# A change to a kernel

A Trainium2 kernel in raw Bass. Each change is traced through the code before it is run; then its result is given, and at the end why.

## The inputs

The reference program's inputs, by name, type and shape:

~~~text
L0_attn_a_x: float32 [4, 512, 128]
L0_attn_a_W: float32 [400, 128]
L0_attn_b_Wi: float32 [128, 128]
L0_attn_b_Wf: float32 [128, 128]
L0_attn_b_Wg: float32 [128, 128]
L0_attn_b_conv_i: float32 [128, 4]
L0_attn_b_conv_f: float32 [128, 4]
L0_attn_b_g_norm_weight: float32 [128]
L0_attn_b_Wo: float32 [128, 128]
L0_ffn_gate_w: float32 [8, 128]
L0_ffn_expert_bias: float32 [8]
L0_ffn_w1: float32 [8, 128, 352]
L0_ffn_w2: float32 [8, 352, 128]
L0_ffn_w3: float32 [8, 128, 352]
~~~

## The kernel

This version passes the check below. Parts that the changes do not touch are left out, as marked.

~~~python
from contextlib import ExitStack
import concourse.bass as bass
from concourse import mybir
F32 = mybir.dt.float32
BF16 = mybir.dt.bfloat16
I32 = mybir.dt.int32
U32 = mybir.dt.uint32
ALU = mybir.AluOpType
ACT = mybir.ActivationFunctionType
AX = mybir.AxisListType
ADD, SUB, MUL = ALU.add, ALU.subtract, ALU.mult
P = 128
B, T, C = 4, 512, 128
NT = B * T // P
TB = T // P
H, HS = 16, 8
VW = HS + 1
GH = 4
NG = H // GH
GROUPS = B * NG
NE, HID = 8, 352
# ... lines 22 to 27 left out
ROWS, OUTS = 12, 8
# ... lines 29 to 50 left out
def build(nc, x, W, Wi, Wf, Wg, conv_i, conv_f, gnw, Wo, gate_w, ebias, w1, w2, w3, out):
# ... lines 52 to 54 left out
    parts_d = nc.dram_tensor("parts", [2, 2, H, 5, HS, T], BF16, kind="Internal").ap()
    gates_d = nc.dram_tensor("gates", [B, 2, 3, H, T], BF16, kind="Internal").ap()
    yr_d = [nc.dram_tensor(f"token_out{m}", [(HT * TOPK + JOBS) * P, C], F32, kind="Internal").ap() for m in range(4)]
    with ExitStack() as ctx:
        def sb(name, shape, dt=F32):
            return ctx.enter_context(nc.sbuf_tensor(name, shape, dt))
        def sem(name):
            return ctx.enter_context(nc.semaphore(name))
        ps = ctx.enter_context(nc.psum_tensor("ps", [P, 8, 512], F32))
        ident = sb("ident", [P, P])
# ... lines 65 to 81 left out
        WT = sb("WT", [P, 3 * C + H])
        gwT = sb("gwT", [P, NE])
        xt = sb("xt", [P, NT, C])
        xh = sb("xh", [P, NT, C])
        xT = sb("xT", [P, NT * P])
# ... lines 87 to 90 left out
        lnr = sb("lnr", [P, NT])
        mneg = sb("mneg", [P, NT])
        shift = sb("shift", [P, NT])
        s_const = sem("s_const")
        s_x = [sem(f"s_x{b}") for b in range(B)]
# ... lines 96 to 98 left out
        s_act = sem("s_act")
        s_pool = sem("s_pool")
        s_var = sem("s_var")
# ... lines 102 to 107 stand in the diff
        count = {"dve": 0, "act": 0, "pool": 0}
        own = {"dve": (nc.vector, s_dve), "act": (nc.scalar, s_act), "pool": (nc.gpsimd, s_pool)}
        def link(ins, who="dve"):
            count[who] += 1
            engine, done = own[who]
            ins.then_inc(done, 1)
            engine.wait_ge(done, count[who])
# ... lines 115 to 117 left out
        def norm_number(n, b):
            return b if n == 0 else B + NORMS.index((n, b))
        def norm_turn(n, b):
            return norm_number(n, b) + 1
        def batch(b):
# ... lines 123 to 128 stand in the diff
        def norm_sums(n, b):
            v = nc.vector
            if n == 0:
# ... lines 132 to 138 left out
            for i in range(TB * b, TB * b + TB):
                ins = v.bn_stats(st6[:, i, :], xt[:, i, :])
            link(ins)
        def norm_moments(n, b):
            v = nc.vector
# ... lines 144 to 150 stand in the diff
            g = nc.gpsimd
            g.wait_ge(s_var, norm_turn(n, b))
            ins = g.tensor_tensor(lnr[:, batch(b)], lnv[:, batch(b)], mhalf[:, 0:TB], ALU.pow)
            if by_scalar(n, b):
                link(ins, who="pool")
                ins = g.tensor_tensor(shift[:, batch(b)], mneg[:, batch(b)], lnr[:, batch(b)], MUL)
            ins.then_inc(s_std, 1)
        def norm_apply(n, b):
            v = nc.vector
            if n:
                v.wait_ge(s_xTp, norm_number(n - 1, b) + 1)
# ... lines 162 to 167 stand in the diff
            a.wait_ge(s_std, norm_turn(1, b))
            for i in range(TB * b + 2 * k, TB * b + 2 * k + 2):
                a.activation(xh[:, i, :], xt[:, i, :], ACT.Identity, bias=shift[:, i:i + 1], scale=lnr[:, i:i + 1]).then_inc(s_nact, 1)
        def turn_tensor(n, b, bank):
# ... lines 172 to 179 stand in the diff
        def turn_scalar(n, b, bank):
            a = nc.scalar
            a.wait_ge(s_xTp, norm_number(n, b) + 1)
            stored = {1: hf_of(b), 2: 1 + hf_of(b), 3: 1 + hf_of(b)}.get(n, 0)
            if stored:
                a.wait_ge(s_xs, 32 * stored)
            a.activation(xT[:, 512 * b:512 * b + 512], ps[:, bank, :], ACT.Copy).then_inc(s_xT, 1)
        def hf_of(b):
            return b // 2
        L8 = sb("L8", [P, HT, NE])
        V8 = sb("V8", [P, HT, NE])
        Q8 = sb("Q8", [P, HT, NE])
        oh = sb("oh", [P, TOPK, HT, NE])
# ... lines 193 to 220 left out
        qk = room[:, 0:2 * B * T].rearrange("p (n b t) -> p n b t", n=2, b=B)
        gk = room[0:3 * H, 2 * B * T:3 * B * T].bitcast(BF16).rearrange("r (b n t) -> r b n t", b=B, n=2)
        w13 = room[:, 0:NE * 2 * HID].rearrange("p (e m h) -> p e m h", e=NE, m=2)
        room2 = sb("room2", [P, 2 * 3 * T])
        part = room2[:, :].bitcast(BF16).rearrange("p (a n k t) -> p a n k t", a=2, n=2, k=3)
        rest = sb("rest", [P, 2, T])
        inlane = rest[:, :, :].rearrange("p n t -> p (n t)").bitcast(BF16).rearrange("p (r l) -> p r l", r=TOPK * HT)
        tiled = sb("tiled", [P, ROWS * C])
        rows = tiled[:, :].rearrange("p (n c) -> p n c", n=ROWS)
# ... lines 230 to 235 left out
        def key_rows_pool(odd):
            g = nc.gpsimd
            if not odd:
                g.wait_ge(s_std, B)
                link(g.memset(tiled[0:96, 4 * C:12 * C], 0.0), who="pool")
                g.memset(tiled[96:99, 4 * C:12 * C].bitcast(BF16), 1.0).then_inc(s_ones, 1)
# ... lines 242 to 244 left out
            g.wait_ge(s_vzp, B)
# ... lines 246 to 260 left out
        mx = asb("mx", [P, B, 2])
# ... lines 262 to 264 left out
        fs = asb("fs", [P, B])
# ... lines 266 to 282 left out
        G3 = turned3[:, 0:9 * TB * H // 2].bitcast(BF16).rearrange("p (b i k h) -> p b i k h", b=3, i=TB, k=3)
        tmp = asb("tmp", [P, 3, GH, VW])
        YS = asb("YS", [P, TB, H, VW])
        rn = asb("rn", [P, TB, H])
        s_wT = sem("s_wT")
        s_wTc = sem("s_wTc")
        s_qkp = sem("s_qkp")
        s_qk = sem("s_qk")
        s_vzp = sem("s_vzp")
        s_vz = sem("s_vz")
        s_l = sem("s_l")
        s_lg = sem("s_lg")
        s_gp = sem("s_gp")
        s_gt = sem("s_gt")
# ... lines 297 to 303 stand in the diff
        s_most = sem("s_most")
# ... lines 305 to 310 stand in the diff
        s_gstore = sem("s_gstore")
        s_early = sem("s_early")
        s_ones = sem("s_ones")
        s_z = sem("s_z")
        s_stack = [sem("s_stack0"), sem("s_stack1")]
        s_fill = sem("s_fill")
# ... lines 317 to 329 left out
        BK_S, BK_D, BK_OFF, BK_DIA, BK_T = 0, 4, 5, 6, 7
# ... lines 331 to 339 left out
        def unit_of(b):
            return 0 if b == 0 else 1
# ... lines 342 to 352 stand in the diff
            sp.dma_start(ebt[:, :], ebias.partition_broadcast(P)).then_inc(s_eb, 16)
        def fill_sync():
            sp = nc.sync
            sp.wait_ge(s_const, 4)
            for t in (QS, KS):
                rows96 = t[72:96].rearrange("p s h t -> p (s h t)").bitcast(F32).rearrange("p (n c) -> p n c", c=C)
                sp.dma_start(rows96, bc(zeros[0:24, :].unsqueeze(1), [24, rows96.shape[1], C])).then_inc(s_fill, 16)
            wide = KS[96:102].rearrange("p s h t -> p (s h t)").bitcast(F32).rearrange("p (n c) -> p n c", c=C)
            sp.dma_start(wide, bc(zeros[0:6, :].unsqueeze(1), [6, wide.shape[1], C])).then_inc(s_fill, 16)
            gates = QS[96:102].rearrange("p s h (n c) -> p (s h n) c", c=P)
            sp.dma_start(gates, bc(onesb[0:6, :].unsqueeze(1), [6, gates.shape[1], P])).then_inc(s_fill, 16)
        def keys_sync(G):
# ... lines 365 to 367 left out
            else:
                sp.wait_ge(s_D, GH * (G - 1))
            if G % 2 == 0:
                heads = slice(GH * (G % NG), GH * (G % NG) + GH)
                to = tiled[99:102, 4 * C:12 * C].bitcast(BF16).rearrange("k (r t) -> k r t", r=GH)
                sp.dma_start(to, gates_d[b, 1, :, heads, :]).then_inc(s_keys[0], 16)
                return
            for r in range(GH):
                sp.dma_start(gate_keys(G, r, slice(99, 102)), gates_d[b, 1, :, GH * (G % NG) + r, :]).then_inc(s_keys[1], 16)
# ... lines 377 to 380 left out
        def gates_store_sync(b):
            sp = nc.sync
# ... lines 383 to 389 stand in the diff
        def rows_of_sync(b, slot, which, first, n, done):
            sp = nc.sync
            src = parts_d[b % 2, which, first:first + n]
            at = first % 8
            for k in range(3):
                to = (QS, KS)[which][24 * k:24 * k + 24, slot, at:at + n, :]
                pieces = src[:, 0:3] if which == 0 else src[:, k:k + 3]
# ... lines 397 to 421 stand in the diff
            keys_sync(0)
            rows_of_sync(0, 0, 1, GH, GH, s_stack[0])
            rows_of_sync(0, 0, 0, GH, GH, s_stack[0])
            keys_sync(1)
# ... lines 426 to 439 stand in the diff
            rows_of_sync(b, slot, 0, 8 * half, 8, s_stack[slot])
            rows_of_sync(b, slot, 1, 8 * half, 8, s_stack[slot])
# ... lines 442 to 448 left out
        def const_pool():
# ... lines 450 to 455 left out
            part1(ident, 0.0)
            triangle(ident, ALU.not_equal, 1.0, 0, [[-1, P]], 1)
            part1(tri, 1.0)
            triangle(tri, ALU.is_ge, 0.0, 0, [[1, P]], -1)
            g.memset(zeros[:, :], 0.0).then_inc(s_const, 1)
            g.memset(onesb[:, :], 1.0).then_inc(s_const, 1)
# ... lines 462 to 474 stand in the diff
            g.iota(iom8[:, :], [[1, NE]], base=-8, channel_multiplier=0, allow_small_or_imprecise_dtypes=True).then_inc(s_const, 1)
            g.iota(iojob[:, :], [[1, JOBS]], base=0, channel_multiplier=0, allow_small_or_imprecise_dtypes=True).then_inc(s_const, 1)
# ... lines 477 to 486 left out
        def bound_turn_tensor(u):
            pe = nc.tensor
            bs = BOUND_UNITS[u]
            n = 2 * len(bs)
# ... lines 491 to 496 stand in the diff
            n = 2 * len(BOUND_UNITS[u])
            pe.wait_ge(s_most, u + 1)
            pe.matmul(ps[:, BK_M, P:P + n], ones[0:n, :], mostd[0:n, u, 0:n], start=True, stop=True).then_inc(s_mxa, 1)
        def unread_tensor(n):
            pe = nc.tensor
            pe.wait_ge(s_const, 1)
            for _ in range(n):
                pe.matmul(ps[:, 6, 3 * P:4 * P], ident[:, :], ident[:, :], start=True, stop=True)
        def weights_tensor():
            pe = nc.tensor
            pe.wait_ge(s_const, 1)
            pe.wait_ge(s_w, 48)
            for n in range(3):
                pe.transpose(ps[:, 7, P * n:P * n + P], Wrows[:, n, :], ident[:, :])
            pe.transpose(ps[:, 7, 3 * P:3 * P + H], Wgr[:, :], ident[0:H, 0:H])
            pe.transpose(ps[:, 7, 3 * P + H:3 * P + H + NE], gwr[:, :], ident[0:NE, 0:NE]).then_inc(s_wT, 1)
        def turn_first_tensor(b):
            if b >= 2:
                nc.tensor.wait_ge(s_xT, b - 1)
            turn_tensor(0, b, b % 2)
        def queries_keys_tensor(b):
            pe = nc.tensor
            pe.wait_ge(s_xT, b + 1)
            if b == 0:
                pe.wait_ge(s_wTc, 2)
# ... lines 522 to 537 stand in the diff
            pe.wait_ge(s_lg, u + 1)
            pe.wait_ge(s_const, 5)
            if u:
                pe.wait_ge(s_gt, 1)
            t, n = unit_tiles(u), TB * H * len(GATE_UNITS[u])
            for o, m in ((0, tri), (n, ones)):
                ins = pe.matmul(ps[:, 6, o:o + n], m[:, :], lg[:, t, :].rearrange("p t h -> p (t h)"), start=True, stop=True)
            ins.then_inc(s_gp, 1)
        def gate_turn_tensor(b):
# ... lines 547 to 549 left out
            pe.wait_ge(s_const, 8)
            if b == 0:
# ... lines 552 to 580 stand in the diff
                ins = a.activation(va[:, i:i + 2, :, 0:HS], src.rearrange("p n (h d) -> p n h d", h=H), ACT.Copy)
            ins.then_inc(s_vz, 1)
        def gates_scalar(u):
# ... lines 584 to 587 left out
            link(a.activation(az[:, t], az[:, t], ACT.Exp, scale=-1.0), who="act")
# ... lines 589 to 595 left out
        def gate_logs_vector(u):
            v = nc.vector
            t = unit_tiles(u)
            v.wait_ge(s_l, u + 1)
            v.scalar_tensor_tensor(lg[:, t], z[:, t], 0.0, az[:, t], ALU.min, SUB).then_inc(s_lg, 1)
        def gate_totals_vector(u):
            v = nc.vector
            bs, nb = unit_batches(u), len(GATE_UNITS[u])
            n = TB * H * nb
            v.wait_ge(s_gp, u + 1)
            own, whole = (ps[:, 6, o:o + n].rearrange("p (b t h) -> p b t h", b=nb, t=TB) for o in (0, n))
            v.tensor_copy(Gt[:, bs, 0, :], own[:, :, 0])
            link(v.tensor_copy(Ct[:, bs, 1, :], whole[:, :, 0]))
            for i in range(2, TB):
                link(v.tensor_tensor(Ct[:, bs, i, :], Ct[:, bs, i - 1, :], whole[:, :, i - 1], ADD))
            v.tensor_tensor(Gt[:, bs, 1:TB, :], Ct[:, bs, 1:TB, :], own[:, :, 1:TB], ADD).then_inc(s_gt, 1)
            v.wait_ge(s_gt, u + 1)
        def gate_parts_vector(u):
            v = nc.vector
            t, bs, nb = unit_tiles(u), unit_batches(u), len(GATE_UNITS[u])
            if u:
                v.wait_ge(s_gTp, 1)
# ... lines 618 to 620 left out
            link(v.tensor_tensor(left, Gt[:, bs], parts[:, :, :, 0, :], SUB))
            link(v.tensor_copy(parts[:, :, :, 1, :], left))
            v.tensor_tensor(parts[:, :, :, 2, :], left, parts[:, :, :, 1, :], SUB).then_inc(s_g3, 1)
        def gate_differences_vector(u):
            v = nc.vector
            bs, nb = unit_batches(u), len(GATE_UNITS[u])
            n = 0
            for i in range(1, TB):
# ... lines 629 to 645 stand in the diff
            v.wait_ge(s_mxt, u + 1)
            link(v.tensor_reduce(most[0:n, u:u + 1], ps[0:n, BK_M, 0:P], AX.X, ALU.max))
            v.tensor_scalar(mostd[0:n, u, 0:n], ident[0:n, 0:n], most[0:n, u:u + 1], None, MUL).then_inc(s_most, 1)
        def bound_scale_vector(u):
# ... lines 650 to 653 left out
            own, both = fs[:, first:last], mxa[:, first:last, :]
            link(v.tensor_scalar(both.rearrange("p b n -> p (b n)"), ps[:, BK_M, P:P + n], 1e-8, None, MUL))
            link(v.tensor_tensor(own, both[:, :, 0], both[:, :, 1], MUL))
            link(v.tensor_scalar(own, own, 1e-20, 1e30, ALU.max, ALU.min))
# ... lines 658 to 667 stand in the diff
                    v.wait_ge(s_part, done + step)
                if step == 0 and n == 1:
                    ins = v.tensor_copy(pt[:, 1, 0, :], qk[:, 1, b, :])
                elif step == 0:
                    ins = v.tensor_scalar(pt[:, 0, 0, :], qk[:, 0, b, :], scale, None, MUL)
                elif step == 1 and n == 1:
                    ins = v.tensor_tensor(rest[:, 1, :], qk[:, 1, b, :], pt[:, 1, 0, :], SUB)
                elif step == 1:
                    ins = v.scalar_tensor_tensor(rest[:, 0, :], qk[:, 0, b, :], scale, pt[:, 0, 0, :], MUL, SUB)
                elif step == 2:
                    ins = v.tensor_copy(pt[:, n, 1, :], rest[:, n, :])
                else:
                    ins = v.tensor_tensor(pt[:, n, 2, :], rest[:, n, :], pt[:, n, 1, :], SUB)
                ins.then_inc(s_part, 1)
# ... lines 682 to 688 stand in the diff
                if n == 0:
                    ins = v.scalar_tensor_tensor(rest[:, 0, :], qk[:, 0, b, :], fs[:, b:b + 1], pt[:, 0, 0, :], MUL, SUB)
                else:
                    ins = v.tensor_tensor(rest[:, 1, :], qk[:, 1, b, :], pt[:, 1, 0, :], SUB)
                ins.then_inc(s_part, 1)
            else:
                v.wait_ge(s_part, done + 6)
                v.tensor_tensor(pt[:, n, 2, :], rest[:, n, :], pt[:, n, 1, :], SUB).then_inc(s_part, 1)
        def parts_scalar(b, step):
# ... lines 698 to 708 stand in the diff
            else:
                a.activation(part[:, b % 2, 1, 0, :], qk[:, 1, b, :], ACT.Copy).then_inc(s_part, 1)
        def decayed_pool(b, n):
# ... lines 712 to 718 left out
            g.tensor_tensor(vp[:, b % 2, n, :, :], va[:, TB * b + j, :, :],
                            bc(dec[:, b, n, :].unsqueeze(2), [P, H, VW]), MUL).then_inc(s_vp, 1)
# ... lines 721 to 726 left out
        FRONT = {'totals': 1, 'parts': 2, 'rows': {3: 1, 4: 2, 5: 3}, 'differences': 6, 'clear': {1: 5, 3: 6},
# ... lines 728 to 738 left out
        for U in range(PAIRS * GROUPS):
# ... lines 740 to 748 left out
        def bank_t_released(what):
# ... lines 750 to 752 left out
            elif kind == "turn":
                pe.wait_ge(s_xT, norm_number(*what[1:]) + 1)
# ... lines 755 to 762 left out
        def scores_tensor(G, p):
# ... lines 764 to 768 left out
            if p == 0 and G == 0:
                pe.wait_ge(s_early, 16 * 7)
            elif p == 0 and (half == 0 or G == 1):
                pe.wait_ge(s_stack[slot], stacked(n))
            if p == 0:
                if G < 2:
                    pe.wait_ge(s_ones, G + 1)
                pe.wait_ge(s_keys[G % 2], 16 * (GH if G % 2 else 1) * (G // 2 + 1))
            if U >= 2:
                pe.wait_ge(s_A, U - 1)
            for u in (2 * p, 2 * p + 1):
                kind, r = PLAN[u]
                bank = ps[:, BK_S + 2 * (U % 2) + u % 2, :]
# ... lines 782 to 795 left out
            for r in heads_of(p):
                hh = GH * G + r
                if hh == 0:
                    pe.wait_ge(s_vz, B)
                turn = bank_t_turns.index(("head", hh)) if diff_banks[hh] == BK_T else -1
                if turn == 0:
                    pe.wait_ge(s_fs, len(BOUND_UNITS))
# ... lines 803 to 828 left out
        def diagonal_sums_tensor(G):
            pe = nc.tensor
            b, g = divmod(G, NG)
            pe.wait_ge(s_PD, GH * (G + 1))
# ... lines 833 to 838 left out
        def turn_sums_tensor(G):
            pe = nc.tensor
            pe.wait_ge(s_O, G + 1)
            for k in range(7):
                bank, at = (BK_OFF, P * k) if k < 3 else (BK_DIA, P * (k - 3))
                ins = pe.transpose(ps[:, bank, at:at + P], OT[:, k, :], ident[:, :])
            ins.then_inc(s_OT, 1)
        def heads_tensor():
            pe = nc.tensor
            pe.wait_ge(s_fill, 64)
# ... lines 849 to 858 left out
                    gate_turn_tensor(FRONT['rows'][U])
# ... lines 860 to 866 left out
        def heads_vector():
            v = nc.vector
            for U in range(LAST):
                if U < PAIRS * GROUPS:
# ... lines 871 to 873 left out
                    bank = BK_S + 2 * (U % 2)
                    v.tensor_scalar(A[:, U % 3, :].bitcast(I32), ps[:, bank:bank + 2, :].rearrange("p k t -> p (k t)").bitcast(I32),
# ... lines 876 to 878 left out
                if U == FRONT['totals'] - 1:
                    gate_logs_vector(1)
                if U == FRONT['totals']:
# ... lines 882 to 889 stand in the diff
                    for n in range(2):
                        bound_vector(FRONT['bounds'][U], n)
                if U == FRONT['most']:
                    bound_most_vector(2)
                if U == FRONT['scale']:
                    bound_scale_vector(2)
                if U in FRONT['clear']:
                    if U == 1:
                        v.wait_ge(s_vz, B)
                    v.memset(ps[:, FRONT['clear'][U], :], 0.0).then_inc(s_zb, 1)
                if 0 < b < B - 1 and k in PARTS_VECTOR:
                    parts_vector(b + 1, PARTS_VECTOR[k])
                if 0 < b < B and k in AT_NORMAL:
# ... lines 903 to 907 left out
        def combine_vector(G):
# ... lines 909 to 913 left out
            v.tensor_tensor(tmp[:], far[:, 0:3], bc(rowf[:, b, 1:TB, hs].unsqueeze(3), [P, 3, GH, VW]), MUL).then_inc(s_Y, 1)
            link(v.tensor_copy(YS[:, 0, hs, :], near[:, 0]))
            v.wait_ge(s_Y, 2 * G + 1)
            v.tensor_tensor(YS[:, 1:TB, hs, :], near[:, 1:4], tmp[:], ADD).then_inc(s_Y, 1)
# ... lines 918 to 921 left out
        def normal_vector(b, n):
# ... lines 923 to 927 left out
            if n == 2:
                xb = xt[:, TB * b:TB * b + TB, :].rearrange("p t (h d) -> p t h d", h=H)
                v.tensor_tensor(xb, xb, YS[:, :, :, 0:HS], ADD).then_inc(s_xa, 1)
                v.wait_ge(s_xa, b + 1)
        def square_scalar(G, p):
# ... lines 933 to 935 left out
            if p == 0 and G % NG == 0:
                a.wait_ge(s_fs, bound_unit(G // NG) + 1)
# ... lines 938 to 948 left out
        def take_sums_scalar(G):
# ... lines 950 to 953 left out
            a.activation(OT[:, :, :].rearrange("p k t -> p (k t)"), ps[:, BK_OFF:BK_DIA + 1, :].rearrange("p k t -> p (k t)")[:, P:1024],
                         ACT.Copy).then_inc(s_O, 1)
        def heads_scalar():
            a = nc.scalar
            for U in range(LAST):
                prepare_heads_scalar(U, True)
                if U < PAIRS * GROUPS:
                    G, p = divmod(U, PAIRS)
                    for r in heads_of(p):
# ... lines 963 to 968 stand in the diff
                    parts_scalar(b + 1, PARTS_SCALAR[k])
                at(U, AT_TAKE, take_sums_scalar)
# ... lines 971 to 973 left out
        def heads_pool():
            g = nc.gpsimd
            for G in range(GROUPS):
                for r in range(GH):
                    u = PLAN.index(("diag", r))
                    hh = GH * G + r
# ... lines 980 to 982 left out
                    g.tensor_tensor(w, w, E[:, hh % 4, :], MUL).then_inc(s_PD, 1)
# ... lines 984 to 1053 left out
        BK_A, BK_B, BK_R, BK_Y, BK_F, BK_I, BK_X = 0, 1, 3, 4, 5, 6, 7
# ... lines 1055 to 1082 left out
        def bank_x_tensor(*which):
            if which in bank_t_turns:
                bank_t_released(bank_t_turns[bank_t_turns.index(which) - 1])
            else:
                bank_t_released(X_USES[X_USES.index(which) - 1])
        def turn_x_tensor(n, b):
            bank_x_tensor("turn", n, b)
# ... lines 1090 to 1097 stand in the diff
                sp.dma_start(w2s[0:hw, :, k, :], w2[:, h0:h0 + hw, :].rearrange("e p c -> p e c")).then_inc(s_ww, 16)
        def prepare_tensor(m, stage):
            pe = nc.tensor
            n, hf = 1 + 2 * (m // 2), m % 2
            if stage == "logits":
                pe.wait_ge(s_xT, norm_number(n, 2 * hf + 1) + 1)
                bank_x_tensor("logits", m)
                for i in range(HT):
                    ii = HT * hf + i
                    ins = pe.matmul(ps[:, BK_X, NE * i:NE * i + NE], xT[:, P * ii:P * ii + P], gwT[:, :], start=True, stop=True)
# ... lines 1108 to 1123 left out
        def prepare_scalar(m, stage):
# ... lines 1125 to 1128 left out
            if stage == "high":
                a.wait_ge(s_eq, m + 1)
                a.activation(injobid[:, :, 0, :], injob[:], ACT.Copy, scale=idhi[:, 0:1]).then_inc(s_in, 1)
# ... lines 1132 to 1139 left out
        def prepare_vector(m, stage):
# ... lines 1141 to 1148 left out
            if stage == "softmax":
# ... lines 1150 to 1155 left out
                v.tensor_tensor(L8[:], lgt, e8(m1[:, :]), SUB).then_inc(s_rd, 1)
# ... lines 1157 to 1162 left out
            for k in range(TOPK):
# ... lines 1164 to 1172 left out
                else:
                    v.tensor_tensor(chosen[:], oh[:, 0], oh[:, 1], ADD).then_inc(s_M, 1)
            if stage == "weigh":
                link(v.tensor_tensor(Q16[:], oh[:], both(L8[:]), MUL))
                v.tensor_reduce(wts[:], Q16[:], AX.X, ADD).then_inc(s_wts, 1)
                v.wait_ge(s_wts, m + 1)
            if stage == "slots":
# ... lines 1180 to 1191 left out
                v.tensor_tensor(base[:], rank, cumE[:].rearrange("p e t -> p t e"), ADD).then_inc(s_rk, 1)
# ... lines 1193 to 1200 left out
            if stage == "spread2":
# ... lines 1202 to 1205 left out
                v.tensor_tensor(injobid[:, :, 1, :], injob[:], bc(idlo[:].rearrange("p k t -> p (k t)").unsqueeze(2), wide), MUL).then_inc(s_in, 1)
# ... lines 1207 to 1256 left out
        def prepare_heads_pool(hh):
            if hh in ROOTS_IN_HEADS:
                norm_root(1, ROOTS_IN_HEADS[hh])
# ... lines 1260 to 1267 left out
        def gather_pool(J):
            g = nc.gpsimd
            m, s = divmod(J, JOBS)
            if s == 0:
# ... lines 1272 to 1278 stand in the diff
                                 bass.IndirectOffsetOnAxis(ap=id_in[:, m % 2, s:s + 1], axis=0)).then_inc(s_row[J % ROWS], 16)
        def return_pool(J):
            g = nc.gpsimd
# ... lines 1282 to 1295 left out
        def add_vector(layer, b):
# ... lines 1297 to 1300 left out
            v.tensor_tensor(xt[:, batch(b), :], xt[:, batch(b), :], y[:, :, 0, :], ADD).then_inc(s_xm, 1)
# ... lines 1302 to 1321 left out
        def turn_scalar_step(m, t):
# ... lines 1323 to 1330 left out
            a.activation(turned[:, n % 2, c0:c1, :].rearrange("p c l -> p (c l)"), ps[:, BK_R, P * c0:P * c1], ACT.Copy).then_inc(s_t, 1)
# ... lines 1332 to 1363 left out
        def job_tensor(J):
            pe = nc.tensor
            m, s = divmod(J, JOBS)
            if J == 0:
                pe.wait_ge(s_ww, 16 * 5)
                pe.wait_ge(s_A, PAIRS * GROUPS)
                pe.wait_ge(s_E, GROUPS * GH)
# ... lines 1371 to 1416 left out
        def take_out_scalar(J):
# ... lines 1418 to 1421 left out
            a.activation(ysb[:, J % OUTS, :], ps[:, BK_Y, 0:P], ACT.Copy).then_inc(s_y, 1)
# ... lines 1423 to 1471 left out
        def mix_vector(J):
# ... lines 1473 to 1478 left out
            v.tensor_tensor(hid[:, J % 2, 0:HID], silu[:, J % 2, :], ps[:, BK_B + J % 2, 0:HID], MUL).then_inc(s_hid, 1)
        def job_vector(J):
            v = nc.vector
            m, s = divmod(J, JOBS)
            if J == 0:
                v.wait_ge(s_D, GROUPS * GH)
# ... lines 1485 to 1538 left out
        def rec_sync():
            sp = nc.sync
            sp.wait_ge(s_S, PAIRS * GROUPS)
            sp.wait_ge(s_D, GROUPS * GH)
# ... lines 1543 to 1548 left out
        def norm_weight_vector():
            v = nc.vector
            v.wait_ge(s_wh, 16 * 7)
            v.tensor_scalar(gnh[:, :], gn[:, :], -0.5, None, MUL).then_inc(s_gnh, 1)
        def project_tensor(b):
            pe = nc.tensor
            pe.wait_ge(s_xT, norm_number(2, b) + 1)
            if b == 0:
                pe.wait_ge(s_wh, 16 * 7)
            for k, bank in enumerate((BK_F, BK_I)):
# ... lines 1559 to 1562 left out
                pe.matmul(ps[:, bank, :], win[:, k, :], xT[:, T * b:T * b + T], start=True, stop=True).then_inc(s_raw, 1)
            bank_x_tensor("gate", b)
            pe.matmul(ps[:, BK_X, :], win[:, 2, :], xT[:, T * b:T * b + T], start=True, stop=True).then_inc(s_raw, 1)
        def taps_scalar(b):
# ... lines 1567 to 1572 left out
            for k, (bank, to) in enumerate(((BK_F, fg), (BK_I, ui))):
                a.wait_ge(s_raw, 3 * b + k + 1)
                a.activation(to[:, b % 2, :], ps[:, bank, :], ACT.Copy, scale=cw[:, k, CONV_K - 1:CONV_K]).then_inc(s_tap, 1)
            a.wait_ge(s_raw, 3 * b + 3)
            a.activation(sg[:, b % 2, :], ps[:, BK_X, :], ACT.Silu).then_inc(s_sg, 1)
        def conv_vector(b, k):
            v = nc.vector
            bank, to, done = ((BK_F, fg, s_cf), (BK_I, ui, s_ci))[k]
# ... lines 1581 to 1586 left out
            ins.then_inc(done, 1)
        def tanh_scalar(b):
            a = nc.scalar
            a.wait_ge(s_cf, b + 1)
            a.activation(th[:, b % 2, :], fg[:, b % 2, :], ACT.Tanh, scale=0.5).then_inc(s_th, 1)
# ... lines 1592 to 1595 left out
        def gate_vector(b):
            v = nc.vector
            v.wait_ge(s_th, b + 1)
            v.tensor_scalar(fg[:, b % 2, :], th[:, b % 2, :], 0.5, 0.5, MUL, ADD).then_inc(s_fg, 1)
        def recur_vector(b):
# ... lines 1601 to 1603 left out
            v.scalar_tensor_tensor(ui[:, b % 2, :], th[:, b % 2, :], 1.0, si[:, b % 2, :], SUB, MUL).then_inc(s_u, 1)
# ... lines 1605 to 1607 left out
            v.tensor_tensor_scan(rec[:, b % 2, :], fg[:, b % 2, :], ui[:, b % 2, :], 0.0, MUL, ADD).then_inc(s_rec, 1)
# ... lines 1609 to 1614 left out
            v.scalar_tensor_tensor(og[:, b % 2, :], rec[:, b % 2, :], gnh[:, 0:1], sg[:, b % 2, :], MUL, MUL).then_inc(s_og, 1)
        def squares_scalar(b):
# ... lines 1617 to 1620 left out
            a.activation(osq[:, b % 2, :], rec[:, b % 2, :], ACT.Square, scale=0.5).then_inc(s_sq, 1)
# ... lines 1622 to 1635 left out
        def means_vector(b):
            v = nc.vector
            v.wait_ge(s_ho, b + 1)
            v.tensor_scalar(msq[:, b, :], ps[:, BK_X, 0:TB], 1.0 / C, LN_EPS, MUL, ADD).then_inc(s_ms, 1)
# ... lines 1640 to 1643 left out
        def output_vector(b):
            v = nc.vector
            v.wait_ge(s_rt, b + 1)
            for t in range(TB):
                i = TB * b + t
                v.scalar_tensor_tensor(xt[:, i, :], ps[:, out_bank(b), P * t:P * t + P], rms[:, b, t:t + 1], xt[:, i, :], MUL, ADD).then_inc(s_xr, 1)
# ... lines 1650 to 1679 left out
        def _(sp):
# ... lines 1681 to 1696 left out
            for b in range(B):
                back_sync(1, b)
                if b % 2:
                    for b2 in (b - 1, b):
                        sp.wait_ge(s_xm, B + b2 + 1)
                        sp.dma_start(out_rows[:, batch(b2), :], xt[:, batch(b2), :]).then_inc(s_out, 16)
            sp.wait_ge(s_out, 16 * B)
        @block.gpsimd
        def _(g):
            const_pool()
            heads_pool()
            for J in range(GROUPS * GH - FIRST_FETCH, ROWS):
                gather_pool(J)
# ... lines 1710 to 1724 stand in the diff
            values_scalar(3)
            gates_scalar(1)
            heads_scalar()
            for J in range(len(TAIL), ALL):
# ... lines 1729 to 1755 stand in the diff
            values_tensor(3)
            heads_tensor()
# ... lines 1758 to 1760 left out
        def _(v):
            norm_stats(0, 0)
# ... lines 1763 to 1784 stand in the diff
            first_parts_vector(1, 1)
            bound_scale_vector(1)
            first_parts_vector(1, 0)
# ... lines 1788 to 1810 left out
~~~

## The check

Each version is built for the chip and then run in the instruction-level simulator with its race detector on. The run must end, and the outputs must be finite and agree with the reference within bounds. A version can fail by a data race, a semaphore race, a deadlock, NaN or inf, wrong values, a read of memory that it has not written, or a refusal by the build. The simulator fills memory that was never written with NaN and refuses most reads of bytes that still belong to an earlier tile.

## Change 1, to the kernel above

~~~diff
--- before.py
+++ after.py
@@ -102,6 +102,7 @@
         s_std = sem("s_std")
         s_norm = sem("s_norm")
         s_nact = sem("s_nact")
+        s_npool = sem("s_npool")
         s_xTp = sem("s_xTp")
         s_xT = sem("s_xT")
         s_out = sem("s_out")
@@ -123,6 +124,8 @@
             return slice(TB * b, TB * b + TB)
         def by_scalar(n, b):
             return n == 1 and b < 3
+        def by_pool(n, b):
+            return n == 0 and b > 0
         def norm_stats(n, b):
             norm_sums(n, b)
             norm_moments(n, b)
@@ -144,7 +147,7 @@
             for i in range(TB * b, TB * b + TB):
                 ins = v.bn_aggr(mv[:, i, :], st6[:, i, :])
             link(ins)
-            if by_scalar(n, b):
+            if by_scalar(n, b) or by_pool(n, b):
                 link(v.tensor_scalar(mneg[:, batch(b)], mv[:, batch(b), 0], -1.0, None, MUL))
             v.tensor_scalar(lnv[:, batch(b)], mv[:, batch(b), 1], LN_EPS, None, ADD).then_inc(s_var, 1)
         def norm_root(n, b):
@@ -162,6 +165,11 @@
             v.wait_ge(s_std, norm_turn(n, b))
             for i in range(TB * b, TB * b + TB):
                 v.tensor_scalar(xh[:, i, :], xt[:, i, :], mv[:, i, 0:1], lnr[:, i:i + 1], SUB, MUL).then_inc(s_norm, 1)
+        def norm_pool(b):
+            g = nc.gpsimd
+            g.wait_ge(s_std, norm_turn(0, b))
+            for i in range(TB * b, TB * b + TB):
+                g.tensor_scalar(xh[:, i, :], xt[:, i, :], mneg[:, i:i + 1], lnr[:, i:i + 1], ADD, MUL).then_inc(s_npool, 1)
         def norm_scalar(b, k):
             a = nc.scalar
             a.wait_ge(s_xTp, norm_number(0, b) + 1)
@@ -172,8 +180,10 @@
             pe = nc.tensor
             if by_scalar(n, b):
                 pe.wait_ge(s_nact, TB * (b + 1))
+            elif by_pool(n, b):
+                pe.wait_ge(s_npool, TB * b)
             else:
-                pe.wait_ge(s_norm, TB * (norm_number(n, b) + 1 - (0 if n == 0 else 3)))
+                pe.wait_ge(s_norm, TB * (norm_number(n, b) + 1 - (0 if n == 0 else 6)))
             for k in range(TB):
                 ins = pe.transpose(ps[:, bank, P * k:P * k + P], xh[:, TB * b + k, :], ident[:, :])
             ins.then_inc(s_xTp, 1)
@@ -297,7 +307,6 @@
         s_dif = sem("s_dif")
         s_exp = sem("s_exp")
         s_gTp = sem("s_gTp")
-        s_gT = sem("s_gT")
         s_g3 = sem("s_g3")
         s_mx = sem("s_mx")
         s_mxt = sem("s_mxt")
@@ -305,6 +314,9 @@
         s_mxa = sem("s_mxa")
         s_fs = sem("s_fs")
         s_part = sem("s_part")
+        s_kpart = sem("s_kpart")
+        s_kstore = sem("s_kstore")
+        s_zp = sem("s_zp")
         s_gpart = sem("s_gpart")
         s_vp = sem("s_vp")
         s_store = sem("s_store")
@@ -342,11 +354,15 @@
         NCONST = 17
         PARTS = 8
         STORES = 16 * 8
+        def parted(b):
+            return PARTS * (b + 1) - 4
+        def stores(b):
+            return STORES * (b + 1) - 16 * 5
         def proj_sync():
             sp = nc.sync
             for b in range(B):
                 sp.dma_start(xt[:, TB * b:TB * b + TB, :], x_rows[:, TB * b:TB * b + TB, :]).then_inc(s_x[b], 16)
-                if b == 0:
+                if b == 1:
                     sp.dma_start(Wrows[:, :, :], W[0:3 * C, :].rearrange("(n p) c -> p n c", p=P)).then_inc(s_w, 16)
                     sp.dma_start(Wgr[:, :], W[3 * C:3 * C + H, :]).then_inc(s_w, 16)
                     sp.dma_start(gwr[:, :], gate_w).then_inc(s_w, 16)
@@ -383,7 +399,8 @@
             sp.wait_ge(s_gpart, b + 1)
             sp.dma_start(gates_d[b].rearrange("n k h t -> (k h) n t"), gk[:, b]).then_inc(s_gstore, 16)
         def store_piece_sync(b, which, k):
-            nc.sync.dma_start(parts_d[b % 2, which, :, k, :, :], part[:, b % 2, which, k % 3, :]).then_inc(s_store, 16)
+            done = s_kstore if b == 0 and which == 1 else s_store
+            nc.sync.dma_start(parts_d[b % 2, which, :, k, :, :], part[:, b % 2, which, k % 3, :]).then_inc(done, 16)
         def store_sync(b, which):
             for k in range((3, 5)[which]):
                 store_piece_sync(b, which, k)
@@ -397,25 +414,25 @@
                 sp.dma_start(to, pieces.rearrange("h k d t -> (k d) h t")).then_inc(done, 16)
         def first_stack_sync():
             sp = nc.sync
-            sp.wait_ge(s_part, 1)
+            sp.wait_ge(s_kpart, 1)
             store_piece_sync(0, 1, 0)
             store_piece_sync(0, 1, 3)
-            sp.wait_ge(s_part, 3)
+            sp.wait_ge(s_kpart, 3)
             store_piece_sync(0, 1, 1)
             store_piece_sync(0, 1, 4)
+            sp.wait_ge(s_kpart, 4)
+            store_piece_sync(0, 1, 2)
+            sp.wait_ge(s_part, 1)
+            store_piece_sync(0, 0, 0)
+            sp.wait_ge(s_part, 3)
+            store_piece_sync(0, 0, 1)
             sp.wait_ge(s_part, 4)
-            store_piece_sync(0, 1, 2)
-            sp.wait_ge(s_part, 5)
-            store_piece_sync(0, 0, 0)
-            sp.wait_ge(s_fill, 64)
-            sp.wait_ge(s_store, 16 * 6)
-            rows_of_sync(0, 0, 1, 0, GH, s_early)
-            sp.wait_ge(s_part, 7)
-            store_piece_sync(0, 0, 1)
-            sp.wait_ge(s_part, PARTS)
             store_piece_sync(0, 0, 2)
             gates_store_sync(0)
-            sp.wait_ge(s_store, STORES)
+            sp.wait_ge(s_fill, 64)
+            sp.wait_ge(s_kstore, 16 * 5)
+            rows_of_sync(0, 0, 1, 0, GH, s_early)
+            sp.wait_ge(s_store, stores(0))
             rows_of_sync(0, 0, 0, 0, GH, s_early)
             sp.wait_ge(s_gstore, 16)
             sp.dma_start(QS[96:99, 0, 0:8, :], gates_d[0, 0, :, 0:8, :]).then_inc(s_early, 16)
@@ -426,14 +443,14 @@
         def stack_sync(n):
             sp, b, half, slot = nc.sync, n // 2, n % 2, n % 2
             if half == 0:
-                sp.wait_ge(s_part, PARTS * (b + 1))
+                sp.wait_ge(s_part, parted(b))
                 if b >= 2:
                     sp.wait_ge(s_stack[0], stacked(2 * b - 4))
                     sp.wait_ge(s_stack[1], stacked(2 * b - 3))
                 store_sync(b, 0)
                 store_sync(b, 1)
                 gates_sync(b)
-                sp.wait_ge(s_store, STORES * (b + 1))
+                sp.wait_ge(s_store, stores(b))
             if n >= 2:
                 sp.wait_ge(s_S, PAIRS * 2 * (n - 1))
                 sp.wait_ge(s_D, 8 * (n - 1))
@@ -462,13 +479,18 @@
             g.memset(ones[:, :], 1.0).then_inc(s_const, 1)
             g.memset(va[:, :, :, HS:VW], 1.0).then_inc(s_const, 1)
             link(g.memset(mhalf[:, :], -0.5), who="pool")
-            norm_root(0, 0)
             part1(identb, 0.0)
             triangle(identb, ALU.not_equal, 1.0, 0, [[-1, P]], 1)
             part1(negmask, 0.0)
             triangle(negmask, ALU.is_ge, NEG, 0, [[0, TB], [1, P]], -1)
-            for b in range(1, B):
+            norm_root(0, 0)
+            for b in (1, 2):
                 norm_root(0, b)
+                norm_pool(b)
+            key_parts_pool(1)
+            norm_root(0, 3)
+            key_parts_pool(3)
+            norm_pool(3)
             key_rows_pool(False)
             part1(trib, 1.0)
             triangle(trib, ALU.is_ge, 0.0, -1, [[1, P]], -1)
@@ -491,6 +513,8 @@
             pe.wait_ge(s_mx, 2 * (bs[-1] + 1))
             if u == 0:
                 pe.wait_ge(s_wTc, 2)
+            else:
+                pe.wait_ge(s_gpart, (1, B)[u - 1])
             pe.transpose(ps[0:n, BK_M, 0:P], mx[:, bs[0]:bs[-1] + 1, :].rearrange("p b n -> p (b n)"), ident[:, :]).then_inc(s_mxt, 1)
         def bound_spread_tensor(u):
             pe = nc.tensor
@@ -522,16 +546,29 @@
             for at, n in enumerate((1, 0)):
                 if b:
                     pe.wait_ge(s_qk, 2 * b - 1 + at)
+                if b == 1:
+                    pe.wait_ge(s_mx, at + 1)
+                if b == 1 and n == 1:
+                    pe.wait_ge(s_kpart, 1)
                 pe.matmul(ps[:, 2 + n, :], WT[:, C * n:C * n + C], xT[:, T * b:T * b + T],
                           start=True, stop=True).then_inc(s_qkp, 1)
+        def first_gates_tensor():
+            pe = nc.tensor
+            pe.wait_ge(s_xT, 1)
+            pe.wait_ge(s_wTc, 2)
+            for t in range(TB):
+                at = 256 * (t % 2) + C
+                ins = pe.matmul(ps[:, 4 + t // 2, at:at + H], xT[:, P * t:P * t + P], WT[:, 3 * C:3 * C + H], start=True, stop=True)
+            ins.then_inc(s_zp, 1)
         def values_tensor(b):
             pe = nc.tensor
             if b:
                 pe.wait_ge(s_vz, b)
+            width = C + H if b else C
             for t in range(TB):
                 i = TB * b + t
-                ins = pe.matmul(ps[:, 4 + t // 2, 256 * (t % 2):256 * (t % 2) + C + H], xT[:, P * i:P * i + P],
-                                WT[:, 2 * C:3 * C + H], start=True, stop=True)
+                ins = pe.matmul(ps[:, 4 + t // 2, 256 * (t % 2):256 * (t % 2) + width], xT[:, P * i:P * i + P],
+                                WT[:, 2 * C:2 * C + width], start=True, stop=True)
             ins.then_inc(s_vzp, 1)
         def gate_sums_tensor(u):
             pe = nc.tensor
@@ -552,29 +589,39 @@
                 pe.wait_ge(s_wTc, 2)
                 pe.wait_ge(s_fs, 1)
             else:
-                pe.wait_ge(s_gT, b)
+                pe.wait_ge(s_gpart, b)
                 pe.wait_ge(s_fs, 2)
             k = b - GATE_UNITS[u][0]
             for i in range(TB):
                 ins = pe.matmul(ps[0:3 * H, 7, P * i:P * i + P], G3[:, k, i, :, :].rearrange("p k h -> p (k h)"), identb[:, :],
                                 start=True, stop=True)
             ins.then_inc(s_gTp, 1)
-        def proj_scalar(b):
+        def weights_scalar():
+            a = nc.scalar
+            a.wait_ge(s_wT, 1)
+            a.activation(WT[:, :], ps[:, 7, 0:3 * C + H], ACT.Copy).then_inc(s_wTc, 1)
+            a.activation(gwT[:, :], ps[:, 7, 3 * C + H:3 * C + H + NE], ACT.Copy).then_inc(s_wTc, 1)
+        def take_scalar(b, at):
+            a = nc.scalar
+            n = (1, 0)[at]
+            a.wait_ge(s_qkp, 2 * b + at + 1)
+            a.activation(qk[:, n, b, :], ps[:, 2 + n, :], ACT.Copy).then_inc(s_qk, 1)
+        def gate_in_scalar(b):
             a = nc.scalar
             if b == 0:
-                a.wait_ge(s_wT, 1)
-                a.activation(WT[:, :], ps[:, 7, 0:3 * C + H], ACT.Copy).then_inc(s_wTc, 1)
-                a.activation(gwT[:, :], ps[:, 7, 3 * C + H:3 * C + H + NE], ACT.Copy).then_inc(s_wTc, 1)
-                turn_scalar(0, b, b % 2)
-            for at, n in enumerate((1, 0)):
-                a.wait_ge(s_qkp, 2 * b + at + 1)
-                a.activation(qk[:, n, b, :], ps[:, 2 + n, :], ACT.Copy).then_inc(s_qk, 1)
-            a.wait_ge(s_vzp, b + 1)
+                a.wait_ge(s_zp, 1)
+            else:
+                a.wait_ge(s_vzp, b + 1)
             src = ps[:, 4:6, :].rearrange("p k (n c) -> p (k n) c", n=2)
             a.activation(z[:, batch(b), :], src[:, :, C:C + H], ACT.Copy).then_inc(s_z, 1)
+        def proj_scalar(b):
+            for at in range(2):
+                take_scalar(b, at)
+            gate_in_scalar(b)
         def values_scalar(b):
             a = nc.scalar
             a.wait_ge(s_const, 6)
+            a.wait_ge(s_vzp, b + 1)
             for k in range(2):
                 i = TB * b + 2 * k
                 src = ps[:, 4 + k, :].rearrange("p (n c) -> p n c", n=2)[:, :, 0:C]
@@ -629,17 +676,17 @@
                 v.tensor_tensor(dec[:, bs, n:n + i, :], bc(Ct[:, bs, i:i + 1, :], [P, nb, i, H]), Gt[:, bs, 0:i, :], SUB)
                 n += i
             v.tensor_tensor(rowf[:, bs, 1:TB, :], Gt[:, bs, 1:TB, :], Ct[:, bs, 1:TB, :], SUB).then_inc(s_dif, 1)
-        def gate_rows_vector(b):
-            v = nc.vector
-            v.wait_ge(s_gTp, b + 1)
-            v.tensor_copy(gk[:, b, 0, :], ps[0:3 * H, 7, :]).then_inc(s_gT, 1)
-            v.wait_ge(s_gT, b + 1)
-            v.tensor_scalar(gk[:, b, 1, :], gk[:, b, 0, :], -1.0, None, MUL).then_inc(s_gpart, 1)
+        def gate_rows_scalar(b):
+            a = nc.scalar
+            a.wait_ge(s_gTp, b + 1)
+            a.activation(gk[:, b, 0, :], ps[0:3 * H, 7, :], ACT.Copy)
+            a.activation(gk[:, b, 1, :], ps[0:3 * H, 7, :], ACT.Copy, scale=-1.0).then_inc(s_gpart, 1)
         def bound_vector(b, at):
             v = nc.vector
             n = (1, 0)[at]
-            v.wait_ge(s_qk, 2 * b + at + 1)
-            v.tensor_reduce(mx[:, b, n:n + 1], qk[:, n, b, :], AX.X, ALU.max, apply_absolute_value=True).then_inc(s_mx, 1)
+            v.wait_ge(s_qkp if b == 0 else s_qk, 2 * b + at + 1)
+            v.tensor_reduce(mx[:, b, n:n + 1], ps[:, 2 + n, :] if b == 0 else qk[:, n, b, :], AX.X, ALU.max,
+                            apply_absolute_value=True).then_inc(s_mx, 1)
         def bound_most_vector(u):
             v = nc.vector
             n = 2 * len(BOUND_UNITS[u])
@@ -658,10 +705,41 @@
             link(v.reciprocal(own, own))
             link(v.tensor_scalar(own, own, 1.25, 1.0, MUL, ALU.min))
             v.tensor_scalar(feps[:, first:last], own, LOG_EPS, None, MUL).then_inc(s_fs, 1)
+        def key_parts_scalar(step):
+            a = nc.scalar
+            if step == 0:
+                a.activation(part[:, 0, 1, 0, :], ps[:, 3, :], ACT.Copy).then_inc(s_kpart, 1)
+            else:
+                a.wait_ge(s_kpart, 2)
+                a.activation(part[:, 0, 1, 1, :], rest[:, 1, :], ACT.Copy).then_inc(s_kpart, 1)
+        def key_parts_pool(step):
+            g = nc.gpsimd
+            g.wait_ge(s_kpart, step)
+            if step == 1:
+                g.wait_ge(s_qk, 1)
+                g.tensor_tensor(rest[:, 1, :], qk[:, 1, 0, :], part[:, 0, 1, 0, :], SUB).then_inc(s_kpart, 1)
+            else:
+                g.tensor_tensor(part[:, 0, 1, 2, :], rest[:, 1, :], part[:, 0, 1, 1, :], SUB).then_inc(s_kpart, 1)
+        def query_parts_scalar(step):
+            a = nc.scalar
+            if step == 0:
+                a.wait_ge(s_fs, 1)
+                a.wait_ge(s_qk, 2)
+                a.activation(part[:, 0, 0, 0, :], qk[:, 0, 0, :], ACT.Copy, scale=fs[:, 0:1]).then_inc(s_part, 1)
+            else:
+                a.wait_ge(s_part, 2)
+                a.activation(part[:, 0, 0, 1, :], rest[:, 0, :], ACT.Copy).then_inc(s_part, 1)
+        def query_parts_vector(step):
+            v = nc.vector
+            v.wait_ge(s_part, step)
+            if step == 1:
+                v.scalar_tensor_tensor(rest[:, 0, :], qk[:, 0, 0, :], fs[:, 0:1], part[:, 0, 0, 0, :], MUL, SUB).then_inc(s_part, 1)
+            else:
+                v.tensor_tensor(part[:, 0, 0, 2, :], rest[:, 0, :], part[:, 0, 0, 1, :], SUB).then_inc(s_part, 1)
         def first_parts_vector(b, n, steps=range(4)):
             v = nc.vector
             pt = part[:, b]
-            done = PARTS * b + (0 if n else 4)
+            done = parted(b - 1) + (0 if n else 4)
             scale = fs[:, b:b + 1]
             for step in steps:
                 if step:
@@ -682,7 +760,7 @@
         def parts_vector(b, step):
             v = nc.vector
             pt = part[:, b % 2]
-            done = PARTS * b
+            done = parted(b - 1)
             n = (step - 1) % 2
             if step in (3, 4):
                 v.wait_ge(s_part, done + (1, 3)[step - 3])
@@ -698,11 +776,11 @@
             a = nc.scalar
             n, k = (step - 1) % 2, step // 5
             if step == 1:
-                a.wait_ge(s_store, STORES * (b - 1))
+                a.wait_ge(s_store, stores(b - 2))
                 a.wait_ge(s_fs, bound_unit(b) + 1)
                 a.wait_ge(s_qk, 2 * b + 2)
             if k:
-                a.wait_ge(s_part, PARTS * b + 4)
+                a.wait_ge(s_part, parted(b - 1) + 4)
                 a.activation(part[:, b % 2, n, 1, :], rest[:, n, :], ACT.Copy).then_inc(s_part, 1)
             elif n == 0:
                 a.activation(part[:, b % 2, 0, 0, :], qk[:, 0, b, :], ACT.Copy, scale=fs[:, b:b + 1]).then_inc(s_part, 1)
@@ -882,8 +960,6 @@
                     gate_totals_vector(1)
                 if U == FRONT['parts']:
                     gate_parts_vector(1)
-                if U in FRONT['rows']:
-                    gate_rows_vector(FRONT['rows'][U])
                 if U == FRONT['differences']:
                     gate_differences_vector(1)
                 if U in FRONT['bounds']:
@@ -963,6 +1039,8 @@
                         gate_scalar(G, r)
                     square_scalar(G, p)
                 b, k = divmod(U, PAIRS * NG)
+                if U in FRONT['rows']:
+                    gate_rows_scalar(FRONT['rows'][U])
                 if U == FRONT['differences'] + 1:
                     decays_scalar(1)
                 if 0 < b < B - 1 and k in PARTS_SCALAR:
@@ -1090,8 +1168,8 @@
             turn_tensor(n, b, BK_X)
         def weights_sync():
             sp = nc.sync
-            sp.wait_ge(s_part, PARTS * B)
-            sp.wait_ge(s_store, STORES * B)
+            sp.wait_ge(s_part, parted(B - 1))
+            sp.wait_ge(s_store, stores(B - 1))
             sp.dma_start(w13[:, :, 0, 0:HID], w1.rearrange("e c h -> c e h")).then_inc(s_ww, 16)
             sp.dma_start(w13[:, :, 1, 0:HID], w3.rearrange("e c h -> c e h")).then_inc(s_ww, 16)
             for k, (h0, hw) in enumerate(HC):
@@ -1272,7 +1350,7 @@
                 g.wait_ge(s_id, m + 1)
                 g.wait_ge(s_xs, 32 * (m + 1))
             if J == 0:
-                g.wait_ge(s_store, STORES * B)
+                g.wait_ge(s_store, stores(B - 1))
             if J >= ROWS:
                 g.wait_ge(s_tp, turns(J - ROWS))
             g.indirect_dma_start(rows[:, J % ROWS, :], None, xs_d[m],
@@ -1710,15 +1788,27 @@
             jobs_pool()
         @block.scalar
         def _(a):
-            proj_scalar(0)
+            a.preload_act_table_set("natural_log_exp_and_others")
+            weights_scalar()
+            turn_scalar(0, 0, 0)
+            gate_in_scalar(0)
             gates_scalar(0)
+            take_scalar(0, 0)
+            key_parts_scalar(0)
+            take_scalar(0, 1)
+            turn_scalar(0, 1, 1)
+            key_parts_scalar(2)
+            query_parts_scalar(0)
             values_scalar(0)
-            turn_scalar(0, 1, 1)
+            take_scalar(1, 0)
+            query_parts_scalar(2)
+            gate_rows_scalar(0)
+            take_scalar(1, 1)
+            gate_in_scalar(1)
             turn_scalar(0, 2, 0)
-            proj_scalar(1)
             values_scalar(1)
+            proj_scalar(2)
             turn_scalar(0, 3, 1)
-            proj_scalar(2)
             values_scalar(2)
             decays_scalar(0)
             proj_scalar(3)
@@ -1729,27 +1819,26 @@
                 job_scalar(J)
         @block.tensor
         def _(pe):
-            unread_tensor(16)
+            unread_tensor(18)
             weights_tensor()
-            unread_tensor(14)
+            unread_tensor(3)
             turn_first_tensor(0)
             unread_tensor(5)
+            first_gates_tensor()
             queries_keys_tensor(0)
+            turn_first_tensor(1)
+            gate_sums_tensor(0)
+            bound_turn_tensor(0)
+            unread_tensor(5)
+            bound_spread_tensor(0)
             values_tensor(0)
-            turn_first_tensor(1)
-            unread_tensor(6)
-            bound_turn_tensor(0)
-            unread_tensor(6)
-            bound_spread_tensor(0)
-            turn_first_tensor(2)
-            unread_tensor(6)
-            gate_sums_tensor(0)
             queries_keys_tensor(1)
             gate_turn_tensor(0)
             values_tensor(1)
-            turn_first_tensor(3)
+            turn_first_tensor(2)
             queries_keys_tensor(2)
             values_tensor(2)
+            turn_first_tensor(3)
             bound_turn_tensor(1)
             queries_keys_tensor(3)
             bound_spread_tensor(1)
@@ -1763,22 +1852,17 @@
             norm_stats(0, 1)
             norm_apply(0, 0)
             norm_stats(0, 2)
-            norm_apply(0, 1)
             norm_stats(0, 3)
             bound_vector(0, 0)
-            norm_apply(0, 2)
+            gate_logs_vector(0)
             bound_vector(0, 1)
-            norm_apply(0, 3)
             bound_most_vector(0)
-            first_parts_vector(0, 1)
-            gate_logs_vector(0)
+            gate_totals_vector(0)
             bound_scale_vector(0)
-            first_parts_vector(0, 0, range(1))
-            gate_totals_vector(0)
             gate_parts_vector(0)
-            first_parts_vector(0, 0, range(1, 4))
-            gate_rows_vector(0)
+            query_parts_vector(1)
             gate_differences_vector(0)
+            query_parts_vector(3)
             bound_vector(1, 0)
             bound_vector(1, 1)
             bound_most_vector(1)
~~~

### Trace

1. Hunks in order.
- `s_npool`, `by_pool` (norm 0, b>0); `mneg` written for those batches; `norm_pool` writes `xh` on GpSimd.
- `turn_tensor`: waits `s_npool >= TB*b`; the `s_norm` offset goes from 3 to 6.
- `s_gT` removed; `s_kpart`, `s_kstore`, `s_zp` added.
- `parted(b)=8(b+1)-4`, `stores(b)=128(b+1)-80`; weight DMAs move behind batch 1.
- Batch-0 key stores count on `s_kstore`; `first_stack_sync` reordered; `stack_sync` recounted.
- `const_pool`: roots, `norm_pool`, `key_parts_pool` interleaved.
- `bound_turn_tensor` waits `s_gpart` for u>0; `queries_keys_tensor(1)` waits `s_mx`, `s_kpart`.
- `first_gates_tensor` writes banks 4/5; `values_tensor(0)` narrows to C.
- `gate_turn_tensor` waits `s_gpart`; `proj_scalar` split; `values_scalar` waits `s_vzp`.
- `gate_rows` moves to ScalarE (bank 7, `gk`); `bound_vector(0,·)` reads banks 3 and 2.
- New key and query part functions (`part`, `rest`, bank 3); remaining waits recounted.
- Scalar, tensor and vector programs reordered; table preload added.

2. `norm_pool`. All operands are SBUF, legal for GpSimd. `(x + mneg)*lnr` equals `(x - mean)*lnr`. `mneg` is linked before the `s_var` increment, and `norm_root` waits `s_var`. `norm_pool(1)` waits `s_std >= 2`, `norm_pool(3)` waits 4, so the read of `lnr` is behind a semaphore, as the Trainium skill, "GPSIMD Engine Reference", demands between Pool instructions. `s_npool` reaches 4, 8, 12 for b = 1, 2, 3, matching `TB*b`.

3. `s_norm`. For n=0, b=0 the wait is 4*(0+1-0) = 4, given by `norm_apply(0,0)`. Later norms lose three more batches, twelve increments, and the offset grows by three units of TB. The count holds.

4. Part counts. `s_part` gets 4 increments in batch 0 (two scalar, two vector): `parted(0)=4`, `parted(1)=12`, `parted(3)=28`. `s_store` gets 3 DMAs in batch 0: `stores(0)=48`, `stores(1)=176`. `s_kstore` gets 5 DMAs, wait 80. `first_parts_vector(1,1)` uses `done = parted(0) = 4`; it follows `query_parts_vector(3)` on VectorE, and its step 1 waits 5. Batch-1 stores are issued only after SP has waited `stores(0)`, so 48 cannot be filled by later DMAs. These sums agree.

5. `s_kpart` chain. Scalar step 0 gives 1; pool step 1 waits 1 and `s_qk >= 1`, gives 2; scalar step 2 waits 2, gives 3; pool step 3 waits 3, gives 4. Each wait has a single possible producer. `qk[:,1,0]` is written by `take_scalar(0,0)`, covered by `s_qk >= 1`.

6. A cycle through Pool? Pool order is root0, root1, norm1, root2, norm2, key1, root3, key3, norm3. key1 needs scalar step 0, which needs `s_qkp >= 1` from `queries_keys_tensor(0)`, which needs nothing of Pool past root0. Scalar step 2 sits behind `turn_scalar(0,1,1)`, needing `turn_first_tensor(1)` and `s_npool >= 4`, produced before key1. `gates_scalar(0)` needs `first_gates_tensor` through `s_zp`. `gate_rows_scalar(0)` waits `s_gTp >= 1`; the PE passes `queries_keys_tensor(1)` first, whose at=1 wait is `s_qk >= 2`, already given by `take_scalar(0,1)`. No cycle forms in the printed lines.

7. Bank 3 in batch 0. `queries_keys_tensor(0)` at=0 writes `ps[:, 3, :]` and raises `s_qkp` to 1. Readers after the change:
- ScalarE `take_scalar(0,0)`: `a.wait_ge(s_qkp, 1)`, then `a.activation(qk[:, n, b, :], ps[:, 2 + n, :], ...)`, n=1, followed by `key_parts_scalar(0)` reading `ps[:, 3, :]` again.
- VectorE `bound_vector(0,0)`: `v.wait_ge(s_qkp if b == 0 else s_qk, 1)`, then `tensor_reduce` over `ps[:, 3, :]`.
Does anything order the two engines? Before the change the reduce waited `s_qk` and read SBUF. Now VectorE reaches it after `norm_stats(0,3)` with only `s_qkp >= 1`. ScalarE's waits ahead of the copy are `s_wT`, `s_xTp`, `s_zp`, `s_qkp` and those in `gates_scalar(0)`; none printed derives from `s_mx`. The first lines of `gates_scalar` are left out; they are unchanged and formerly ran alongside a reduce that came after `take`, so they cannot have waited for `s_mx` from it in both orders by design, and no printed line does. The Trainium skill, "PSUM — Partial Sum Buffer", states that a ScalarE read with a VectorE read on one bank and quadrant collides, reads against reads included. Both read all 128 partitions of bank 3. The pair is unordered on every schedule.

8. Bank 2 likewise. `bound_vector(0,1)` waits `s_qkp >= 2` and reads `ps[:, 2, :]`; it follows `gate_logs_vector(0)`, which waits `s_l`, so it comes after `gates_scalar(0)`. `take_scalar(0,1)` reads the same bank after the same `gates_scalar(0)`, with only `s_qkp >= 2`. Neither waits for the other, so a second ScalarE/VectorE pair shares a bank.

9. Overwrite of banks 2/3 by batch 1. at=0 waits `s_qk >= 1`, `s_mx >= 1`, `s_kpart >= 1`; at=1 waits `s_qk >= 2`, `s_mx >= 2`. All batch-0 readers are covered against the PE write; these waits order the PE only, not the readers among themselves.

10. Banks 4/5. `first_gates_tensor` writes columns 128..143 and 384..399; `gate_in_scalar(0)` reads after `s_zp`. `values_tensor(0)` writes the same banks with no wait of its own. It follows `bound_spread_tensor(0)`, waiting `s_most`, which VectorE raises after `gate_logs_vector(0)` waited `s_l`, produced behind the `z` copy. `gate_sums_tensor(0)` also waits `s_lg >= 1`. That chain closes it. `values_tensor(1)` waits `s_vz >= 1`, after `values_scalar(0)`.

11. Bank 6. The `unread_tensor(5)` after `gate_sums_tensor(0)` writes `ps[:, 6, 384:512]` while `gate_totals_vector(0)` reads `ps[:, 6, 0:128]` after `s_gp >= 1`. The unread matmuls follow `bound_turn_tensor(0)`, which waits only `s_mx >= 2`. VectorE then runs `bound_most_vector(0)` after `s_mxt`, and `gate_totals_vector(0)` with nothing waiting for those five matmuls. Previously every unread matmul came before `gate_sums_tensor(0)` in PE order, so `s_gp` covered them. Now a PE write and a VectorE read share bank 6 at disjoint columns unordered, which the same PSUM page also counts as a collision.

12. Bank 7. `gate_turn_tensor(0)` waits `s_fs >= 1`; `gate_rows_scalar(0)` waits `s_gTp`. The value of `BK_M` is left out; the new `s_gpart >= 1` wait in `bound_turn_tensor(1)` guards it if it is 7. `turn_first_tensor(2)` waits `s_xT >= 1` for bank 0, and `turn_first_tensor(3)` waits 2 for bank 1, matching the scalar turns.

13. `rest` reuse. `first_parts_vector(1,1)` step 1 writes `rest[:,1]`, last read by pool key step 3. No printed wait on `s_kpart >= 4` stands on VectorE's path before it, except indirectly through `norm_pool(3)` and later PE work; this is a further possible gap, met later than steps 7 and 11.

14. Weighing. Counts and the deadlock search close. The earliest fault is step 7: ScalarE and VectorE read bank 3 with no order, then bank 2 (step 8), then the PE write against the VectorE read in bank 6 (step 11), which involves a write and so does not depend on read pairs being reported. The forecast is a PSUM bank conflict reported as a data race.

Verdict before the run: it fails with a data race (chance of passing: 10 in 100).

### Result

The version failed with a data race.

~~~text
PsumBankConflict: PSUM bank conflict (core 0): Activation READ(ps) and the earlier DVE READ(ps) both use PSUM bank 3, partitions 0-31, and nothing orders them: the earlier instruction is DVE instruction #44 and engine Activation is only synchronized with DVE instructions through #23.
Prior Instruction I-10531 : DVE TensorReduce wait:S[s_qkp]>=1 out=[dt.float32@mx_set+1:[[8, 128], [1, 1]]] in=[dt.float32@ps_set+1536:[[4096, 128], [1, 512]]] op=AluOpType.max axis=AxisListType.X apply_absolute_value=True  update:S[s_mx]++1
Current Instruction I-1449 : ACT Activation wait:S[s_qkp]>=1 out=[dt.float32@room_set+2048:[[6144, 128], [1, 512]]] in=[dt.float32@ps_set+1536:[[4096, 128], [1, 512]], 0, 1, 0] func=ActivationFunctionType.Copy  update:S[s_qk]++1
~~~

## Trying a fix

Step 7: the message pairs `bound_vector(0, 0)`, DVE #44, with `take_scalar(0, 0)` on bank 3; Activation is synchronized only through #23. Steps 8 and 11 stand too. Each copy must wait for its reduce, and the five unread matmuls must precede `gate_sums_tensor(0)`.

~~~diff
--- before.py
+++ after.py
@@ -606,4 +606,6 @@
             n = (1, 0)[at]
             a.wait_ge(s_qkp, 2 * b + at + 1)
+            if b == 0:
+                a.wait_ge(s_mx, at + 1)
             a.activation(qk[:, n, b, :], ps[:, 2 + n, :], ACT.Copy).then_inc(s_qk, 1)
         def gate_in_scalar(b):
@@ -1828,7 +1830,7 @@
             queries_keys_tensor(0)
             turn_first_tensor(1)
+            unread_tensor(5)
             gate_sums_tensor(0)
             bound_turn_tensor(0)
-            unread_tensor(5)
             bound_spread_tensor(0)
             values_tensor(0)
~~~

`s_mx` counts 1 and 2 order both batch-0 reduces before ScalarE's copies and the second bank 3 read. `s_gp` now covers the unread matmuls. No cycle appears: before the second reduce VectorE needs `s_l`, which `gates_scalar(0)` supplies before either copy. For step 13, `bound_most_vector(1)` waits on PE work behind `norm_pool(3)`, after key step 3. The remaining risk is a hidden conflict in the reordered front or in left-out lines. Chance of passing: 77 in 100.

The patched version passed the check.

The run confirms the two edits together; neither was tested alone, and the patched version was not run on a chip. They cure the fault: in batch 0 banks 2 and 3 each have one reader at a time, and the five unread matmuls in bank 6 are done before VectorE reads it. Each batch-0 copy gives up its overlap with the reduce of its own bank; the bank 3 copy and the key part behind it may still run beside the bank 2 reduce. The `s_mx` wait in `queries_keys_tensor(1)` is now covered by `s_qk` and could go. The forecast's "`gates_scalar(0)` supplies" rests on an unprinted `s_l` increment.

## Why change 1 failed

The rule comes from the Trainium skill, "PSUM — Partial Sum Buffer": two engines may not use one bank and quadrant at once, ScalarE read against VectorE read included. On a chip, overlapping reads raise the collision error and mostly return wrong data. Before the change the reduce read the SBUF copy behind `s_qk`, so ScalarE alone read the queries and keys in banks 2 and 3.

The trace in hindsight. Step 7 decided it. Step 11 is false in one detail: `bound_turn_tensor(0)` does not wait only on `s_mx`, it also waits `s_wTc >= 2`. That is a ScalarE count, and it leaves the bank 6 pair unordered. Step 13 is wrong to call the `rest` reuse a possible gap, since the indirect chain it names orders it. Step 2 overstates its page: the wait is asked for where a different Q7 core wrote the partitions, and here each core reads `lnr` on its own partitions.

Step 7's argument that the left-out lines of `gates_scalar` cannot wait for `s_mx` does not hold: before the change `gates_scalar(0)` ran after both copies, so such a wait would have closed no cycle in the printed lines. The message settles that no wait there orders the pair. Steps 8 and 10 rested on the unprinted increment of `s_l`, step 11's columns 0:128 on the unprinted `GATE_UNITS`, and step 12 on the unprinted `BK_M`.

The bank 2 pair of step 8 and the bank 6 pair of step 11 were reported by no run; the patch orders both. The `rest[:, 1, :]` reuse of step 13 stays in the patched version and the checker accepts it. The printed lines order it: `key_parts_pool(3)` precedes `norm_pool(3)` on GpSimd, `turn_first_tensor(3)` waits `s_npool >= 12` ahead of `bound_turn_tensor(1)`, and `bound_most_vector(1)` waits `s_mxt >= 2` ahead of `first_parts_vector(1, 1)`.

To carry over. When a change adds or moves an engine's access to a PSUM bank, such as a read moved from an SBUF copy back to the bank it came from, list the accesses that the other engines make to the same bank and quadrants, reads as well as writes. Check that semaphores order each such pair, since a shared wait on the matmul orders each reader after that matmul, not the readers against each other.
